# A change to a kernel

A Trainium2 kernel in raw Bass. Each change is traced through the code before it is run; then its result is given, and at the end why.

## The inputs

From the reference program:

~~~python
kernel_name = 'mk_conv_attn_hybrid_d2_conv_nchw256_r2_85c0ba'
~~~

The reference program's inputs, by name, type and shape:

~~~text
x: float32 [4, 128, 32, 32]
L0_conv_Wg: float32 [64, 128]
L0_conv_bg: float32 [64]
L0_conv_Wt: float32 [64, 128]
L0_conv_bt: float32 [64]
L0_conv_Wp: float32 [64, 128]
L0_conv_bp: float32 [64]
L0_conv_Wo: float32 [128, 64]
L0_conv_bo: float32 [128]
L1_attn_Wcq: float32 [128, 48]
L1_attn_q_norm_w: float32 [48]
L1_attn_Wq_nope: float32 [48, 512]
L1_attn_Wq_rope: float32 [48, 512]
L1_attn_Wckv: float32 [128, 32]
L1_attn_kv_norm_w: float32 [32]
L1_attn_Wk_nope: float32 [32, 512]
L1_attn_Wv: float32 [32, 512]
L1_attn_Wk_rope: float32 [128, 32]
L1_attn_W_imp: float32 [128, 1]
L1_attn_Wsel_k: float32 [128, 1024]
L1_attn_Wsel_v: float32 [128, 512]
L1_attn_Wwin_k: float32 [128, 1024]
L1_attn_Wwin_v: float32 [128, 512]
L1_attn_Wgate: float32 [128, 3]
L1_attn_Wproj: float32 [512, 128]
L1_ffn_router_w: float32 [8, 128]
L1_ffn_w1: float32 [8, 341, 128]
L1_ffn_w2: float32 [8, 128, 341]
L1_ffn_w3: float32 [8, 341, 128]
~~~

## The kernel

This version passes the check below. Parts that the changes do not touch are left out, as marked.

~~~python
from contextlib import ExitStack
import numpy as np
import concourse.bass as bass
from concourse import mybir
F32 = mybir.dt.float32
F32R = mybir.dt.float32r
BF16 = mybir.dt.bfloat16
ALU = mybir.AluOpType
ACT = mybir.ActivationFunctionType
AX = mybir.AxisListType.X
P = 128
B, C, T = 4, 128, 1024
NT = T // P
CH = 512
NC = T // CH
# ... lines 16 to 18 left out
NG = NH // HG
HP = HG // 2
NOPE, HALF = 32, 16
HD = NOPE + 2 * HALF
VD = 32
NW, RW = HP * NOPE, HP * HALF
KEEP, WINDOW = 256, 64
SCALE = 1.0 / 8.0
NE, HID = 8, 341
# ... lines 28 to 39 left out
NSIDE = NH // HP
def program(nc, d, out):
    with ExitStack() as top:
# ... lines 43 to 48 left out
        d = dict(d, wvp=kept("wvp", (NG, P, C)), qh=kept("qh", (B, NG, 6, P, T)), kwh=kept("kwh", (B, NG, 4, P, T)),
                 ksh=kept("ksh", (B, NG, 4, P, KEEP)), vwh=kept("vwh", (B, NT, P, NH * VD)),
                 vsh=kept("vsh", (B, KEEP // P, P, NH * VD)), k1ah=kept("k1ah", (B, P, T)),
# ... lines 52 to 64 left out
def heads_part(nc, d, ps, ident, eps, sb):
# ... lines 66 to 71 left out
    m.before = sb("before", [P, P])
    m.below = sb("below", [P, P])
    m.ones = sb("ones", [P, P])
    m.iota = sb("iota", [P, KEEP])
# ... lines 76 to 98 left out
    m.selh = sb("selh", [C, KEEP], F32R)
    m.sell = sb("sell", [C, KEEP], F32R)
# ... lines 101 to 106 left out
    m.rope = sb("rope", [P, 2, CH])
    m.vals = sb("vals", [P, 2, CH])
    m.x = sb("x", [C, T])
    arena = sb("arena", [P, 12 * T])
# ... lines 111 to 124 left out
def weights_and_constants(nc, m, d):
# ... lines 126 to 139 left out
    with nc.Block() as block:
        consts = [(sqn, "wqn_t"), (kblk, "wk_t"), (vblk, "wv_t"), (wpr, "wproj"), (m.ident, "ident"),
                  (m.cos, "cos"), (m.sin, "sin"), (m.cos_t, "cos_t"), (m.sin_t, "sin_t"),
                  (m.before, "before"), (m.below, "below"), (m.iota, "iota"), (m.earlier, "tie"), (m.wt2, "wt2"),
# ... lines 144 to 157 left out
        def _(dve):
# ... lines 159 to 165 left out
            for n, (hi, lo, raw) in enumerate(splits):
                dve.wait_ge(s["s_high"], n + 1)
                dve.tensor_tensor(lo, raw, hi.bitcast(F32), ALU.subtract).then_inc(s["s_low"], 1)
# ... lines 169 to 176 left out
        def _(act):
            act.wait_ge(s["s_raw"], 16 * len(splits))
            for hi, lo, raw in splits:
                act.copy(hi, raw).then_inc(s["s_high"], 1)
# ... lines 181 to 185 left out
            for g in range(NG):
                pe.matmul(m.ps[0:QR2, 0, g * P:(g + 1) * P], sqn[:, g, :], kblk[:, g, :], start=True, stop=True)
                mm = pe.matmul(m.ps[:, 1, g * P:(g + 1) * P], vblk[:, g, :], wpr[:, g, :], start=True, stop=True)
            mm.then_inc(s["s_mm"], 1)
    phase_end(nc, s)
    stack.close()
def in_order(engine, sem):
    done = [0]
    def run(ins):
        done[0] += 1
        ins.then_inc(sem, 1)
        engine.wait_ge(sem, done[0])
    return run
def each_tile(col, n):
    return col.unsqueeze(2).to_broadcast([P, col.shape[1], n])
def each_token(row, n):
    return row.unsqueeze(1).to_broadcast([P, n, row.shape[1]])
def fills(b, kind, g, c):
    return [("fill", b, kind, g, c, comp) for comp in (("rope", "rot", "nope", "abs") if kind == "q" else ("rope", "rot", "nope"))]
def nonlocal_steps(b):
    units = NC * NT
    todo = [("proj", b, c) for c in range(NC)] + [("va", b)] + [("approx", b, t) for t in range(NT)] + [("turn", b)]
    todo += [("score", b, 0), ("score", b, 1)]
    for u in range(units):
        todo += [("value", b, u)] + ([("score", b, u + 2)] if u + 2 < units else [])
        if u % NT == NT - 1:
            todo.append(("y", b, u // NT))
    todo += [("wo", b, c) for c in range(NC)] + [("kept", b, "t2")] + ([("load", b + 1)] if b + 1 < B else [])
    return todo + [("tokens", b, k) for k in range(2)] + [("stats", b)] + [("turnx", b, k) for k in range(2)] + \
        [("pa", b, k) for k in range(2)]
def early_steps(b):
# ... lines 217 to 226 stand in the diff
        last = job
        if vals:
            todo.append(("vals", b) + vals.pop(0))
# ... lines 230 to 236 stand in the diff
    total, whole = max(sum(map(cost, one)), 0.1), sum(map(cost, other))
    todo, spent, given, at = [], 0.0, 0.0, 0
    for step in one:
        todo.append(step)
        spent += cost(step)
        while at < len(other) and given <= whole * spent / total:
            todo.append(other[at])
            given += cost(other[at])
            at += 1
    return todo + other[at:]
def phase_steps():
    keys = [("k", g, c) for g in range(NG) for c in range(NC)]
# ... lines 249 to 271 stand in the diff
    def __init__(self, m):
        sm = m.small
        self.x, self.y = m.x, m.tokf[0:CI, 2 * T:3 * T]
        self.va = m.tokf[:, T:2 * T].rearrange("p (t n) -> p t n", t=NT)
        self.th_a, self.ph_a, self.th_b, self.ph_b = m.scr[:, 0, :], m.scr[:, 1, :], m.th_b[:], m.k1b[:]
        self.negm, self.mrow, self.rden = sm[:, 0:NT], m.mrow, m.rden
        self.t_tok = m.rawqf[:, 0:T]
        self.xn = m.rawqf[:, T:2 * T]
        self.pa = m.rawqf[:, 2 * T:2 * T + NT * A_N].rearrange("p (t n) -> p t n", t=NT)
        pa = self.pa
        self.mv = sm[:, 16:32].rearrange("p (t n) -> p t n", t=NT)
        self.std, self.rstd = sm[:, 32:40], sm[:, 40:48]
        self.st = sm[:, 48:96].rearrange("p (t n) -> p t n", t=NT)
        self.cq, self.ckv, self.kr = pa[:, :, A_CQ:A_KV], pa[:, :, A_KV:A_KR], pa[:, :, A_KR:A_IMP]
        self.imp, self.gate = pa[:, :, A_IMP], pa[:, :, A_GATE:A_N]
        self.ssq, self.rms, self.rrms = sm[:, 96:112], sm[:, 112:128], sm[:, 128:144]
        self.gsum, self.gexp, self.gnm, self.gtot = sm[:, 144:147], sm[:, 148:151], sm[:, 152:153], sm[:, 153:154]
        self.grec = sm[:, 154:155]
        self.cnt = sm[:, 160:192].rearrange("p (t n) -> p t n", t=NT)
        self.earlier = m.obuf[:, 3 * T - NT * NT:3 * T].rearrange("p (a b) -> p a b", a=NT)
        self.xh, self.xl = m.scr[:, 0, :], m.scr[:, 1, :]
        self.rank, self.kept, self.far, self.pos = sm[:, 192:200], sm[:, 200:208], sm[:, 208:216], sm[:, 216:224]
        self.k1tok = m.obuf[:, 0:T].rearrange("p (t n) -> p t n", t=NT)
        self.cqn = m.cqn
        self.tmp = m.obuf[:, 2 * T:2 * T + NT * QR].rearrange("p (t n) -> p t n", t=NT)
        self.ro = m.tokf[:, 0:6 * P].rearrange("p (k t n) -> p k t n", k=6, t=NT)
        self.junk = [m.tokf[:, k * T:(k + 1) * T] for k in range(2)]
        self.score = m.tokf[:, 2 * T:3 * T]
        self.spread = m.tokf[:, 3 * T:4 * T].rearrange("p (t n) -> p t n", t=NT)
        self.spare = [[x[:, 1 - k, :] for x in (m.xnh, m.xnl)] for k in range(2)]
    def onehot(self, b, t):
        half, at = divmod(t, NT // 2)
        return self.spare[b % 2][half][:, at * KEEP:(at + 1) * KEEP]
# ... lines 305 to 309 left out
HEAD_SEMS = "fill_ready emptied_dve emptied_act hi_done added lo_done t2_kept k1_kept "
def nonlocal_tensor(pe, m, s, step):
    e, ps, b = m.views, m.ps, step[1]
    kind = step[0]
# ... lines 314 to 342 left out
    elif kind == "score":
# ... lines 344 to 383 left out
def nonlocal_scalar(act, m, s, step):
    e, ps, b = m.views, m.ps, step[1]
    kind = step[0]
# ... lines 387 to 393 left out
    elif kind == "score":
# ... lines 395 to 413 left out
def nonlocal_vector(dve, m, s, step):
    e, ps, b = m.views, m.ps, step[1]
    kind = step[0]
# ... lines 417 to 434 left out
    elif kind == "approx":
# ... lines 436 to 438 left out
        dve.tensor_reduce(e.negm[:, t:t + 1], ps[:, k:k + 2, :].rearrange("p a n -> p (a n)"), AX, ALU.max,
# ... lines 440 to 445 left out
    elif kind == "y":
# ... lines 447 to 451 left out
        dve.tensor_tensor(e.y[:, cc], ps[0:CI, 2 + c, :], e.rden[0:CI, :], ALU.mult).then_inc(s["chain_y"], 1)
# ... lines 453 to 462 left out
    elif kind == "stats":
# ... lines 464 to 467 left out
        for t in range(NT):
            ins = dve.bn_aggr(e.mv[:, t, :], e.st[:, t, :])
        ins.then_inc(s["chain_n"], 1)
# ... lines 471 to 474 left out
        for t in range(NT):
            dve.tensor_scalar(e.xn[:, t * P:(t + 1) * P], e.t_tok[:, t * P:(t + 1) * P], e.mv[:, t, 0:1],
                              e.rstd[:, t:t + 1], ALU.subtract, ALU.mult).then_inc(s["xn_done"], 1)
# ... lines 478 to 488 left out
def early_tensor(pe, m, s, b, name):
# ... lines 490 to 502 left out
    elif name == "key":
# ... lines 504 to 508 left out
    elif name == "spread":
        pe.wait_ge(s["spread_done"], b + 1)
        for t in range(NT):
            mm = pe.transpose(ps[:, 2 + t // 4, (t % 4) * P:(t % 4 + 1) * P], e.spread[:, t, :], m.ident[:])
        mm.then_inc(s["turned"], 1)
    elif name == "place":
# ... lines 515 to 518 left out
    elif name == "gather":
        pe.wait_ge(s["onehot_done"], NT * (b + 1))
        pe.wait_ge(s["xn_lo"], b + 1)
        for t in range(NT):
            for k, x in enumerate((e.xh, e.xl)):
                mm = pe.matmul(ps[:, 3, 0:KEEP], x[:, t * P:(t + 1) * P],
# ... lines 525 to 527 left out
def early_scalar(act, m, s, b, name):
# ... lines 529 to 541 left out
    elif name == "key":
# ... lines 543 to 550 left out
    elif name == "spread":
        act.copy(e.xh, e.xn).then_inc(s["xn_hi"], 1)
        act.wait_ge(s["turned"], b + 1)
        for k in range(2):
            act.copy(e.score[:, k * CH:(k + 1) * CH], ps[:, 2 + k, :]).then_inc(s["score_done"], 1)
    elif name == "gather":
        act.wait_ge(s["gathered"], b + 1)
        act.copy(m.selh[:], ps[:, 3, 0:KEEP]).then_inc(s["selh_done"], 1)
def early_vector(dve, m, s, run, b, name, t):
    e, ps = m.views, m.ps
    if name == "squares":
        dve.wait_ge(s["pa_copied"], 2 * (b + 1))
        run(dve.tensor_tensor(e.tmp, e.cq, e.cq, ALU.mult))
        dve.tensor_reduce(e.ssq[:, 0:NT], e.tmp, AX, ALU.add).then_inc(s["ssq_done"], 1)
        dve.wait_ge(s["ssq_done"], 2 * b + 1)
        run(dve.tensor_tensor(e.tmp[:, :, 0:KVR], e.ckv, e.ckv, ALU.mult))
        dve.tensor_reduce(e.ssq[:, NT:2 * NT], e.tmp[:, :, 0:KVR], AX, ALU.add).then_inc(s["ssq_done"], 1)
        dve.tensor_copy(e.spread, e.imp.unsqueeze(2).to_broadcast([P, NT, P])).then_inc(s["spread_done"], 1)
        dve.wait_ge(s["gate_sum"], b + 1)
        run(dve.tensor_reduce(e.gnm, ps[:, 0, 0:3], AX, ALU.max, negate=True))
        dve.tensor_scalar(e.gsum, ps[:, 0, 0:3], e.gnm, None, ALU.add).then_inc(s["gate_diff"], 1)
    elif name == "latents":
        dve.wait_ge(s["rms_done"], 2 * (b + 1))
        run(dve.reciprocal(e.rrms, e.rms))
        run(dve.tensor_tensor(e.tmp, e.cq, each_tile(e.rrms[:, 0:NT], QR), ALU.mult))
        dve.tensor_tensor(e.cqn[:, :, 0:QR], e.tmp, each_token(m.qnw[:], NT), ALU.mult)
        dve.tensor_tensor(e.cqn[:, :, CQ2:QR2], e.tmp, each_token(m.qnw[:], NT), ALU.mult).then_inc(s["cqn_done"], 1)
    elif name == "low":
# ... lines 579 to 583 left out
    elif name == "chosen":
        dve.wait_ge(s["selh_done"], b + 1)
        dve.tensor_tensor(m.sell[:], ps[:, 3, 0:KEEP], m.selh[:].bitcast(F32), ALU.subtract)\
            .then_inc(s["sell_done"], 1)
    elif name == "key":
        if b > 0:
            dve.wait_ge(s["k1_kept"], 64 * b)
        run(dve.tensor_tensor(m.v1[:], e.ckv, each_tile(e.rrms[:, NT:2 * NT], KVR), ALU.mult))
        dve.tensor_tensor(m.v1[:], m.v1[:], each_token(m.kvnw[:], NT), ALU.mult).then_inc(s["v1_done"], 1)
        dve.wait_ge(s["v1_done"], b + 1)
        run(dve.tensor_scalar(e.kr, e.kr, 1.0 / NH, None, ALU.mult))
        ro = e.ro
        xr, xi = e.kr[:, :, 0:HALF], e.kr[:, :, HALF:2 * HALF]
        dve.tensor_tensor(ro[:, 0], xr, m.cos[:], ALU.mult)
        dve.tensor_tensor(ro[:, 1], xi, m.sin[:], ALU.mult)
        dve.tensor_tensor(ro[:, 2], xr, m.sin[:], ALU.mult)
        run(dve.tensor_tensor(ro[:, 3], xi, m.cos[:], ALU.mult))
        dve.tensor_tensor(ro[:, 4], ro[:, 0], ro[:, 1], ALU.subtract)
        run(dve.tensor_tensor(ro[:, 5], ro[:, 2], ro[:, 3], ALU.add))
        pieces = ((0, KVR, m.v1[:]), (NOPE, HALF, ro[:, 4]), (NOPE + HALF, HALF, ro[:, 5]))
        for at, n, src in pieces:
            ins = dve.tensor_copy(e.k1tok[:, :, at:at + n].bitcast(F32R), src)
        run(ins)
        for at, n, src in pieces:
            ins = dve.tensor_tensor(e.k1tok[:, :, HD + at:HD + at + n].bitcast(F32R), src, e.k1tok[:, :, at:at + n],
                                    ALU.subtract)
        ins.then_inc(s["k1_done"], 1)
        dve.wait_ge(s["gate_exp"], b + 1)
        run(dve.tensor_reduce(e.gtot, e.gexp, AX, ALU.add))
        run(dve.reciprocal(e.grec, e.gtot))
        dve.tensor_scalar(m.gates[:], e.gexp, e.grec, None, ALU.mult).then_inc(s["gates_done"], 1)
        run(dve.memset(e.cnt, 0.0))
    elif name == "count":
        if t == 0:
            dve.wait_ge(s["score_done"], 2 * (b + 1))
            dve.wait_ge(s["k1_done"], b + 1)
        own, junk = e.imp[:, t:t + 1], e.junk[t % 2]
        lo, hi = t * P, (t + 1) * P
        if t > 0:
            dve.tensor_scalar(junk[:, 0:lo], e.score[:, 0:lo], own, None, ALU.is_ge, ALU.add,
                              accum_out=e.cnt[:, t, 0:1])
# ... lines 625 to 634 stand in the diff
        dve.wait_ge(s["kept_done"], b + 1)
        run(dve.tensor_scalar(e.far, e.kept, -4.0 * T, 4.0 * T, ALU.mult, ALU.add))
    elif name == "gather":
        dve.wait_ge(s["pos_summed"], b + 1)
        totals = ps[:, 2, NT:2 * NT].unsqueeze(1).to_broadcast([P, NT, NT])
        run(dve.tensor_tensor(e.earlier, totals, m.earlier[:], ALU.mult))
        run(dve.tensor_reduce(e.pos, e.earlier, AX, ALU.add))
        run(dve.tensor_tensor(e.pos, e.pos, e.far, ALU.add))
        run(dve.tensor_tensor(e.pos, ps[:, 2, 0:NT], e.pos, ALU.add))
        for t in range(NT):
            dve.tensor_scalar(e.onehot(b, t), m.iota[:], e.pos[:, t:t + 1], None, ALU.is_equal)\
                .then_inc(s["onehot_done"], 1)
def phase_block(nc, m, kept):
    ps, d = m.ps, m.d
    stack = ExitStack()
    s = open_sems(nc, stack, NONLOCAL_SEMS + EARLY_SEMS + HEAD_SEMS + " ".join("pair_stored%d" % k for k in range(PAIRS)) +
                  " vals_stored0 vals_stored1")
    def width(kind):
        return KEEP if kind == "s" else CH
    def pair(n, kind):
        return m.pairs[:, n % PAIRS, 0, 0:width(kind)], m.pairs[:, n % PAIRS, 1, 0:width(kind)]
    with nc.Block() as block:
        @block.sync
        def _(sp):
            for step in STEPS:
                b = step[1]
                if step[0] == "load":
                    sp.wait_ge(s["t2_done"], NC * b)
                    sp.dma_start(m.x[:], d["x_next"][b - 1]).then_inc(s["x_loaded"], 16)
                elif step[0] == "va":
                    sp.wait_ge(s["hi_ready"], 4 * (b + 1))
                    sp.dma_start(m.th_b[0:64, :].bitcast(F32), m.scr[0:64, 0, :].bitcast(F32)).then_inc(s["th_moved"], 16)
                elif step[0] == "turn":
                    sp.wait_ge(s["mrow_done"], b + 1)
                    sp.dma_start(m.th_b[64:65, :].bitcast(F32), m.mrow).then_inc(s["mrow_moved"], 16)
                elif step[0] == "kept" and step[2] == "t2":
                    sp.wait_ge(s["t2_done"], NC * (b + 1))
                    sp.dma_start(kept[b].t2, m.t2[:]).then_inc(s["t2_kept"], 16)
                elif step[0] == "kept":
                    sp.wait_ge(s["k1_copied"], 2 * (b + 1))
                    sp.dma_start(kept[b].k1a, m.k1a[:].bitcast(F32)).then_inc(s["k1_kept"], 16)
                    sp.dma_start(kept[b].k1b, m.k1b[0:HD].bitcast(F32)).then_inc(s["k1_kept"], 16)
                    sp.wait_ge(s["v1_done"], b + 1)
# ... lines 678 to 693 stand in the diff
                                 m.pairs[:, n % PAIRS, :, 0:w].bitcast(F32)).then_inc(s["pair_stored%d" % (n % PAIRS)], 16)
                elif step[0] == "vals":
                    n = VALS.index(step)
                    sp.wait_ge(s["emptied_act"], n + 1)
                    dst = kept[b].vw if step[2] == "w" else kept[b].vs
                    sp.dma_start(dst[step[3]], m.vals[:, n % 2, :]).then_inc(s["vals_stored%d" % (n % 2)], 16)
            for k in range(PAIRS):
                sp.wait_ge(s["pair_stored%d" % k], 16 * len(range(k, len(HALVES_OF), PAIRS)))
            for k in range(2):
                sp.wait_ge(s["vals_stored%d" % k], 16 * len(range(k, len(VALS), 2)))
            sp.wait_ge(s["t2_kept"], 16 * B)
            sp.wait_ge(s["k1_kept"], 64 * B)
            sp.wait_ge(s["x_loaded"], 16 * (B - 1))
            sp.wait_ge(s["th_moved"], 16 * B)
            sp.wait_ge(s["mrow_moved"], 16 * B)
        @block.tensor
        def _(pe):
            for step in STEPS:
                b = step[1]
                if step[0] == "early":
                    early_tensor(pe, m, s, b, step[2])
                    continue
                if step not in FILLS:
                    nonlocal_tensor(pe, m, s, step)
                    continue
                n = FILLS.index(step)
                if n >= BANKS:
# ... lines 721 to 727 stand in the diff
                else:
                    pe.wait_ge(s["xnl_done"], 2 * (b + 1))
                normal = (m.xnh[:, b % 2], m.xnl[:, b % 2])
                if step[0] == "vals":
                    x, w = (normal, m.wv) if step[2] == "w" else ((m.selh, m.sell), m.wsv)
                    tt = slice(step[3] * P, (step[3] + 1) * P)
                    pe.matmul(bank, x[0][:, tt], w[0][:], start=True, stop=False)
                    pe.matmul(bank, x[1][:, tt], w[0][:], start=False, stop=False)
                    mm = pe.matmul(bank, x[0][:, tt], w[1][:], start=False, stop=True)
                elif step[2] == "q":
                    _, _, _, g, c, comp = step
                    k, cc = ("rope", "rot", "nope", "abs").index(comp), slice(c * CH, (c + 1) * CH)
                    pe.wait_ge(s["cq_lo"], 2 * (b + 1))
                    pe.matmul(bank, m.wq_a[:, g, k, :], m.cqs[0:QR2, cc], start=True, stop=False)
                    mm = pe.matmul(bank, m.wq_b[:, g, k, :], m.cqs[0:QR2, cc], start=False, stop=True)
                else:
                    _, _, kind, g, c, comp = step
                    k, cc = ("rope", "rot", "nope").index(comp), slice(c * CH, c * CH + width(kind))
                    x, w = (normal, m.wk) if kind == "k" else ((m.selh, m.sell), m.ws)
                    bank = bank[:, 0:width(kind)]
                    pe.matmul(bank, w[0][:, g, k, :], x[0][:, cc], start=True, stop=False)
                    pe.matmul(bank, w[0][:, g, k, :], x[1][:, cc], start=False, stop=False)
                    mm = pe.matmul(bank, w[1][:, g, k, :], x[0][:, cc], start=False, stop=True)
                mm.then_inc(s["fill_ready"], 1)
        @block.scalar
        def _(act):
            for step in STEPS:
                if step[0] == "early":
                    early_scalar(act, m, s, step[1], step[2])
                elif step[0] == "vals":
                    n, v = FILLS.index(step), VALS.index(step)
                    act.wait_ge(s["fill_ready"], n + 1)
                    if v >= 2:
                        act.wait_ge(s["vals_stored%d" % (v % 2)], 16 * (v // 2))
                    act.copy(m.vals[:, v % 2, :], ps[:, 4 + n % BANKS, :]).then_inc(s["emptied_act"], 1)
                elif step in HALVES_OF:
                    n = HALVES_OF.index(step)
                    if n >= PAIRS:
                        act.wait_ge(s["pair_stored%d" % (n % PAIRS)], 16 * (n // PAIRS))
                    hi, lo = pair(n, step[2])
                    if step[0] == "round":
                        j = ADDS.index(("add",) + step[1:])
                        act.wait_ge(s["added"], j + 1)
                        act.copy(hi, m.rope[:, j % 2, 0:width(step[2])]).then_inc(s["hi_done"], 1)
                    else:
# ... lines 773 to 779 stand in the diff
            for step in STEPS:
                if step[0] == "early" and step[2] == "place":
                    pool.wait_ge(s["xn_hi"], step[1] + 1)
                    pool.tensor_tensor(m.views.xl, m.views.xn, m.views.xh.bitcast(F32), ALU.subtract)\
                        .then_inc(s["xn_lo"], 1)
                elif step[0] == "add":
# ... lines 786 to 792 stand in the diff
                                       ALU.add).then_inc(s["added"], 1)
                elif step[0] == "round":
                    n = HALVES_OF.index(step)
                    j = ADDS.index(("add",) + step[1:])
                    hi, lo = pair(n, step[2])
                    pool.wait_ge(s["hi_done"], n + 1)
                    pool.tensor_tensor(lo, m.rope[:, j % 2, 0:width(step[2])], hi.bitcast(F32), ALU.subtract)\
                        .then_inc(s["lo_done"], 1)
        @block.vector
        def _(dve):
            run = in_order(dve, s["chain"])
# ... lines 804 to 823 stand in the diff
                    ins.then_inc(s["emptied_dve"], 1)
                else:
                    nonlocal_vector(dve, m, s, step)
    phase_end(nc, s)
    stack.close()
def units():
    found = []
    for br, c in SUMS:
        for j in range(KEEP // P if br == 1 else NT):
            q0, q1 = c * CH, (c + 1) * CH
            if br != 1:
                q0 = max(q0, j * P)
            if br == 2:
                q1 = min(q1, j * P + WN)
            if q0 < q1:
                found.append((br, c, j, q0, q1 - q0))
    return found
SUMS = [(1, 0), (2, 0), (1, 1), (2, 1), (0, 0), (0, 1)]
UNITS = units()
LAST = [max(u for u, x in enumerate(UNITS) if x[:2] == k) for k in SUMS]
LOCAL = LAST[3] + 1
SCORES = 3
SPARES = 3
PIECES = 2
PROBS = 4
def preparation(side):
    max0 = [("max0", side, h, i, part) for h in range(HP) for i in range(NT) for part in range(1 + (i >= NT // 2))]
    max1, max2 = [[(kind, side, h, k) for h in range(HP) for k in range(NT // 2)] for kind in ("max1", "max2")]
    todo = max2 + max1[:3] + [("rows", side, 2)] + max1[3:] + max0[:3] + [("rows", side, 1)] + max0[3:]
    return todo + [("whole", side, 0)]
def exact_pass(w):
    todo, pieces = [], []
    if w % 2 == 0 and w > 0:
        pieces = [("divide", w - 1, len(SUMS) - 1, piece) for piece in range(PIECES)] + [("proj", w - 1, 1)]
    for u in range(len(UNITS) + 1):
        if u < len(UNITS):
            todo.append(("scores", w, u))
        ready = range(u - 2, u) if u >= 2 and u % 2 == 0 else range(u - 1, u) if u == len(UNITS) else ()
        for done in ready:
            todo.append(("products", w, done))
        for done in ready:
            if done in LAST:
                k = LAST.index(done)
                todo.append(("sum", w, k))
                if w % 2 == 1 and (k < len(SUMS) - 1 or w == NSIDE - 1):
                    pieces += [("divide", w, k, piece) for piece in range(PIECES)]
                    if SUMS[k][0] == 0:
                        pieces.append(("proj", w, SUMS[k][1]))
        todo += pieces[:1]
        pieces = pieces[1:]
    return todo + pieces
def window(w, prepare):
    exact = exact_pass(w)
    units_of = [x for x in exact if x[0] == "scores"]
    total = sum(UNITS[x[2]][4] for x in units_of)
    todo, seen, at = [], 0, 0
    for x in exact:
        todo.append(x)
        if x in units_of:
            seen += UNITS[x[2]][4]
            n = len(prepare) * seen // total
            todo += prepare[at:n]
            at = n
    return todo + prepare[at:]
class Plan:
    def __init__(self, steps, sides, loads):
        self.steps, self.sides, self.loads = steps, sides, loads
        self.fills = self.of(("max0", "max1", "max2", "rows", "proj"))
    def of(self, kinds):
        return [x for x in self.steps if x[0] in kinds]
    def up_to(self, kind, side):
        return max(n for n, x in enumerate(self.fills) if x[0] == kind and x[1] == side) + 1
    def count(self, *step):
        return self.of((step[0],)).index(step) + 1
    def loaded(self, which, side):
        return sum(x == which and y <= side and y % 2 == side % 2 for x, y in self.loads)
    def nth(self, side):
        return self.sides.index(side)
def block_plan(last):
    sides = [k for k in range(1, NSIDE + 1) if k < NSIDE or not last]
    steps = []
    for w in range(NSIDE):
        steps += window(w, preparation(w + 1) if w + 1 in sides else [])
        if w + 1 in sides:
            steps.append(("rows", w + 1, 0))
    loads = [x for w in range(NSIDE) for x in (("whole", w + 1), ("local", w + 2)) if x[1] < NSIDE or not last]
# ... lines 910 to 913 left out
def attention_part(nc, d, ps, ident, eps, sb):
# ... lines 915 to 930 left out
    m.ksa, m.ksb = [sb(n + "_s", [P, 2, HP, KEEP], F32R) for n in ("ksa", "ksb")]
# ... lines 932 to 934 left out
    m.vs = sb("vs_s", [P, 2, KEEP // P, NW])
# ... lines 936 to 979 left out
def turns(nc, m, plan, cur, nxt):
    ps = m.ps
    stack = ExitStack()
    s = open_sems(nc, stack, "t2_loaded gates_loaded stored near0 near1 keys0 keys1 far0 far1 late0 late1 "
                             "rows0 rows1 rows2 fill_ready emptied scores_ready exp_done products_done "
# ... lines 985 to 988 left out
    def two(x, side):
        return x[HP * NOPE * (side % 2):HP * NOPE * (side % 2 + 1)].rearrange("(h r) n -> r h n", h=HP)
    with nc.Block() as block:
        @block.sync
        def _(sp):
            def local(side):
                k, src = side % 2, cur if side < NSIDE else nxt
                g, own = side % NSIDE // 2, side % NSIDE
                if side >= 2 and cur is not None:
                    sp.wait_ge(s["products_done"], len(UNITS) * (side - 2) + LOCAL)
                near, keys = s["near%d" % k], s["keys%d" % k]
                for at, comp in ((0, 2), (32, 4), (64, 3), (96, 5)):
                    sp.dma_start(m.qa[at:at + 32, k].bitcast(F32), two(src.q[g, comp], side)).then_inc(near, 16)
                for at, comp in ((0, 0), (32, 2), (64, 0), (96, 2)):
                    sp.dma_start(m.kwa[at:at + 32, k].bitcast(F32), two(src.kw[g, comp], side)).then_inc(near, 16)
                for at, comp in ((0, 0), (32, 2), (64, 0), (96, 2)):
                    sp.dma_start(m.ksa[at:at + 32, k].bitcast(F32), two(src.ks[g, comp], side)).then_inc(keys, 16)
                for at, comp in ((0, 2), (32, 4)):
                    sp.dma_start(m.qb[at:at + 32, k].bitcast(F32), two(src.q[g, comp], side)).then_inc(keys, 16)
                for at, comp in ((0, 1), (32, 3)):
                    sp.dma_start(m.kwb[at:at + 32, k].bitcast(F32), two(src.kw[g, comp], side)).then_inc(keys, 16)
                    sp.dma_start(m.ksb[at:at + 32, k].bitcast(F32), two(src.ks[g, comp], side)).then_inc(keys, 16)
                vv = slice(NW * own, NW * (own + 1))
                sp.dma_start(m.vw[:, k], src.vw[:, :, vv].rearrange("t p n -> p t n")).then_inc(s["late%d" % k], 16)
                sp.dma_start(m.vs[:, k], src.vs[:, :, vv].rearrange("t p n -> p t n")).then_inc(s["late%d" % k], 16)
            def whole(side):
# ... lines 1015 to 1019 left out
                for at, comp in ((0, 0), (32, 4), (64, 1), (96, 5)):
                    sp.dma_start(m.q1a[at:at + 32, k].bitcast(F32), two(src.q[g, comp], side)).then_inc(far, 16)
                sp.dma_start(m.k1a[:, k].bitcast(F32), src.k1a).then_inc(far, 16)
                for at, comp in ((0, 0), (32, 4)):
                    sp.dma_start(m.q1b[at:at + 32, k].bitcast(F32), two(src.q[g, comp], side)).then_inc(late, 16)
                sp.dma_start(m.k1b[0:HD, k].bitcast(F32), src.k1b).then_inc(late, 16)
                sp.dma_start(m.v1[:, k].rearrange("p t n -> p (t n)"), src.v1).then_inc(late, 16)
            def row(side, br):
                nth = plan.nth(side)
                sp.wait_ge(s["emptied"], plan.fills.index(("rows", side, br)) + 1)
# ... lines 1030 to 1044 left out
            if cur is not None:
                for c in range(NC):
                    cc = slice(c * CH, (c + 1) * CH)
                    sp.wait_ge(s["emptied"], plan.fills.index(("proj", NSIDE - 1, c)) + 1)
# ... lines 1049 to 1052 left out
            for k in range(2):
                n_local = sum(x == "local" and side % 2 == k for x, side in plan.loads)
                n_whole = sum(x == "whole" and side % 2 == k for x, side in plan.loads)
                sp.wait_ge(s["near%d" % k], 16 * NEAR * n_local)
                sp.wait_ge(s["keys%d" % k], 16 * KEYS * n_local)
# ... lines 1058 to 1060 left out
        def _(pe):
            waited = set()
            def once(name, count):
                if count > 0 and (name, count) not in waited:
                    waited.add((name, count))
                    pe.wait_ge(s[name], count)
            def fill(n, kind, side, *a):
# ... lines 1068 to 1079 left out
                elif kind == "max1":
                    h, pair = a
                    once("near%d" % k, 16 * NEAR * plan.loaded("local", side))
                    once("keys%d" % k, 16 * KEYS * plan.loaded("local", side))
                    for i in range(2):
                        t = 2 * pair + i
                        mm = pe.matmul(bank[:, i * KEEP:(i + 1) * KEEP], m.qa[:, k, h, t * P:(t + 1) * P],
                                       m.ksa[:, k, h, :], start=True, stop=True)
                elif kind == "max2":
                    h, pair = a
                    once("near%d" % k, 16 * NEAR * plan.loaded("local", side))
                    for i in range(2):
                        t = 2 * pair + i
                        k0 = max(0, t * P - WINDOW)
                        pe.matmul(bank[:, i * KEEP:i * KEEP + WN], m.qa[:, k, h, t * P:(t + 1) * P],
                                  m.kwa[:, k, h, k0:k0 + WN], start=True, stop=True, skip_group_check=True)
                        mm = pe.matmul(bank[:, i * KEEP:i * KEEP + WN], m.ident_bf[:],
# ... lines 1097 to 1104 left out
                elif kind == "proj":
                    c, g = a[0], side // 2
                    cc = slice(c * CH, (c + 1) * CH)
                    pe.wait_ge(s["divided"], plan.count("divide", side, SUMS.index((0, c)), PIECES - 1))
# ... lines 1109 to 1111 left out
                mm.then_inc(s["fill_ready"], 1)
            def scores(side, u):
                br, c, j, q0, w = UNITS[u]
                k = side % 2
                if side > 0:
# ... lines 1117 to 1119 left out
                    else:
                        once("keys%d" % k, 16 * KEYS * plan.loaded("local", side))
# ... lines 1122 to 1146 left out
            def products(side, u):
                br, c, j, q0, w = UNITS[u]
                n = side * len(UNITS) + u
                k = side * len(SUMS) + SUMS.index((br, c))
# ... lines 1151 to 1167 left out
            for step in plan.steps:
# ... lines 1169 to 1172 left out
                elif step in plan.fills:
                    fill(n, *step)
                    n += 1
        @block.scalar
        def _(act):
            if cur is not None:
                act.wait_ge(s["gates_loaded"], 16)
            for step in plan.steps:
# ... lines 1181 to 1191 left out
                if kind == "sum":
# ... lines 1193 to 1196 left out
                    if side % 2 == 0 and side > 0:
                        act.wait_ge(s["fill_ready"], plan.fills.index(("proj", side - 1, c)) + 1)
# ... lines 1199 to 1202 left out
        def _(pool):
            for step in plan.of(("divide",)):
# ... lines 1205 to 1208 left out
                nth = plan.count(*step)
                o = m.products[:, br, cc]
                pool.wait_ge(s["inverse_done"], nth)
                pool.tensor_tensor(o, o, m.sums[:, br, cc], ALU.mult).then_inc(s["divided"], 1)
# ... lines 1213 to 1216 left out
        def _(dve):
# ... lines 1218 to 1220 left out
            for step in plan.steps:
                kind, side = step[:2]
                if kind == "whole":
                    dve.wait_ge(s["emptied"], plan.up_to("max0", side))
                    dve.tensor_reduce(negs[0], partial, AX, ALU.max, negate=True).then_inc(s["max_done"], 1)
# ... lines 1226 to 1232 left out
                if step not in plan.fills:
# ... lines 1234 to 1236 left out
                dve.wait_ge(s["fill_ready"], n)
                if kind == "max0":
                    _, _, h, i, part = step
                    w = min((part + 1) * CH, (i + 1) * P) - part * CH
                    ins = dve.tensor_reduce(partial[:, h, i, part:part + 1], bank[:, 0:w], AX, ALU.max)
                elif kind in ("max1", "max2"):
                    _, _, h, pair = step
                    w = KEEP if kind == "max1" else WN
                    at = h * NT + 2 * pair
                    ins = dve.tensor_reduce(negs[1 if kind == "max1" else 2][:, at:at + 2],
                                            bank.rearrange("p (i n) -> p i n", i=2)[:, :, 0:w], AX, ALU.max,
                                            negate=True)
                elif kind == "rows":
# ... lines 1250 to 1252 left out
                    ins = dve.tensor_copy(m.mrows[:, br, :].bitcast(F32R), bank[0:HP * NT, 0:P])
                else:
                    cc = slice(step[2] * CH, (step[2] + 1) * CH)
                    ins = dve.tensor_tensor(m.t2[:, cc], m.t2[:, cc], bank, ALU.add)
                ins.then_inc(s["emptied"], 1)
    phase_end(nc, s)
    stack.close()
TILES_OF = B * T // P
PAIRS_OF = 2 * TILES_OF
SLOTS = PAIRS_OF + NE - 1
# ... lines 1263 to 1282 left out
def route_block(nc, m, d, t2_dram, sb):
# ... lines 1284 to 1291 left out
    before = sb("before_b", [P, P], F32)
# ... lines 1293 to 1299 left out
    pr, gt, rank, pos, prior, other_prior = [sb(n, [P, TILES_OF, NE], F32)
                                             for n in ("pr", "gt", "rank", "pos", "prior", "prior2")]
    chosen = sb("chosen", [P, 3, TILES_OF, NE], F32)
    more = sb("more", [P, TILES_OF, NE * NE], F32)
    same = sb("same", [P, TILES_OF, NE * NE], F32)
    count = sb("count", [P, 4, NE], F32)
    above = sb("above", [P, SLOTS, NE], F32)
# ... lines 1307 to 1315 left out
    with nc.Block() as block:
# ... lines 1317 to 1333 left out
        def _(pe):
# ... lines 1335 to 1357 left out
            pe.matmul(ps[:, 5, 0:TILES_OF * NE], before[:], flat(chosen[:, 2]), start=True, stop=True)
            pe.matmul(ps[:, 6, 0:TILES_OF * NE], ones[:], flat(chosen[:, 2]), start=True, stop=True)\
                .then_inc(s["counted"], 1)
        @block.scalar
        def _(act):
# ... lines 1363 to 1376 left out
            for k, (hi, lo) in enumerate((m.w1, m.w3)):
                act.copy(hi[:].rearrange("p e n -> p (e n)"), raw[k][:]).then_inc(s["w_hi"], 1)
# ... lines 1379 to 1401 left out
        def _(dve):
# ... lines 1403 to 1411 left out
            for b in range(B):
# ... lines 1413 to 1415 left out
                for t in range(NT * b, NT * (b + 1)):
                    dve.tensor_scalar(xe[0][:, t, 0:P], m.t_tok[:, t, :], mv[:, t, 0:1], rstd[:, t:t + 1], ALU.subtract,
                                      ALU.mult).then_inc(s["xn_done"], 1)
            dve.wait_ge(s["logits_done"], 1)
            lg = ps[:, 4, 0:TILES_OF * NE].rearrange("p (t e) -> p t e", t=TILES_OF)
            run(dve.tensor_reduce(top[:], lg, AX, ALU.max))
            dve.tensor_tensor(pr[:], lg, each_tile(top[:], NE), ALU.subtract).then_inc(s["shifted"], 1)
            dve.wait_ge(s["exp_done"], 1)
            run(dve.tensor_reduce(tot[:], pr[:], AX, ALU.add))
            run(dve.reciprocal(inv[:], tot[:]))
            run(dve.tensor_tensor(pr[:], pr[:], each_tile(inv[:], NE), ALU.mult))
            other = pr[:].unsqueeze(2).to_broadcast([P, TILES_OF, NE, NE])
            own = pr[:].unsqueeze(3).to_broadcast([P, TILES_OF, NE, NE])
            four = lambda x: x[:].rearrange("p t (a b) -> p t a b", a=NE)
            dve.tensor_tensor(four(more), other, own, ALU.is_gt)
            run(dve.tensor_tensor(four(same), other, own, ALU.is_equal))
            dve.wait_ge(s["small_loaded"], 16 * 6)
            run(dve.tensor_tensor(same[:], same[:], each_token(tie[:].rearrange("p a b -> p (a b)"), TILES_OF), ALU.mult))
            run(dve.tensor_tensor(more[:], more[:], same[:], ALU.add))
            run(dve.tensor_reduce(rank[:], four(more), AX, ALU.add))
            run(dve.tensor_scalar(chosen[:, 2], rank[:], 1.5, None, ALU.is_lt))
            for k in range(2):
                dve.tensor_scalar(chosen[:, k], rank[:], float(k), None, ALU.is_equal)
            run(dve.tensor_tensor(gt[:], pr[:], chosen[:, 2], ALU.mult))
            dve.tensor_reduce(tot[:], gt[:], AX, ALU.add).then_inc(s["chosen_done"], 1)
# ... lines 1441 to 1443 left out
            run(dve.tensor_tensor(gt[:], gt[:], each_tile(inv[:], NE), ALU.mult))
# ... lines 1445 to 1453 left out
            tiles, base, end, start = [count[:, k, :] for k in range(4)]
            by_step = more[:, 0:NE, 0:TILES_OF]
            run(dve.tensor_tensor(by_step, all_.unsqueeze(2).to_broadcast([P, NE, TILES_OF]), each_token(steps[:], NE),
                                  ALU.is_gt))
            run(dve.tensor_reduce(tiles, by_step, AX, ALU.add))
            square = same[:, 0, :].rearrange("p (a b) -> p a b", a=NE)
            run(dve.tensor_tensor(square, tiles.unsqueeze(1).to_broadcast([P, NE, NE]), tie[:], ALU.mult))
            run(dve.tensor_reduce(base, square, AX, ALU.add))
            dve.tensor_scalar(start, base, float(P), None, ALU.mult)
            run(dve.tensor_tensor(end, base, tiles, ALU.add))
# ... lines 1464 to 1466 left out
            for k in range(2):
                run(dve.tensor_tensor(picked[k], chosen[:, k], pos[:], ALU.mult))
                run(dve.tensor_reduce(slot[:, k, :], picked[k], AX, ALU.add))
            dve.tensor_copy(where[:], slot[:]).then_inc(s["placed"], 1)
            gated = [same[:, :, k * NE:(k + 1) * NE] for k in range(2)]
            for k in range(2):
                run(dve.tensor_tensor(gated[k], chosen[:, k], gt[:], ALU.mult))
                run(dve.tensor_reduce(m.gate[:, k, :], gated[k], AX, ALU.add))
            run(dve.tensor_tensor(above[:], places[:].unsqueeze(2).to_broadcast([P, SLOTS, NE]), each_token(end, SLOTS),
                                  ALU.is_ge))
            run(dve.tensor_reduce(owner_f[:], above[:], AX, ALU.add))
            run(dve.tensor_scalar(owner_f[:], owner_f[:], float(NE - 1), None, ALU.min))
            run(dve.tensor_copy(m.owner[:], owner_f[:]))
            for k, (hi, lo) in enumerate((m.w1, m.w3)):
                dve.wait_ge(s["w_hi"], k + 1)
                dve.tensor_tensor(lo[:].rearrange("p e n -> p (e n)"), raw[k][:],
                                  hi[:].rearrange("p e n -> p (e n)").bitcast(F32), ALU.subtract)
# ... lines 1484 to 1488 left out
def experts_block(nc, m, out, sb):
# ... lines 1490 to 1507 left out
    def tiles(g):
# ... lines 1509 to 1511 left out
    with nc.Block() as block:
        @block.sync
        def _(sp):
            for g in range(loads):
                if g >= 3:
                    last = tiles(g - 3)[-1]
                    for k in range(4):
                        sp.wait_ge(s["put%d" % k], 16 * puts_before(last + 1, k))
                n = len(tiles(g))
# ... lines 1521 to 1538 left out
        def _(pe):
            def turn_x(g):
# ... lines 1541 to 1543 left out
                for i in range(len(tiles(g))):
# ... lines 1545 to 1602 left out
        def _(act):
            def upper(g):
                n = len(tiles(g)) * P
# ... lines 1606 to 1643 left out
        def _(dve):
            def lower(g):
                n = len(tiles(g)) * P
# ... lines 1647 to 1649 left out
            def middle(i):
# ... lines 1651 to 1654 left out
                dve.tensor_tensor(m.mid[:, i % 2, :], ps[:, 2 + i % 2, 0:HIDP], m.act_s[:, i % 2, :], ALU.mult)\
                    .then_inc(s["mid_done"], 1)
            def low(i):
                dve.wait_ge(s["hi_done"], i + 1)
                for n, kk in ((P, slice(0, (KH - 1) * P)), (LAST_ROWS, slice((KH - 1) * P, KH * P))):
                    ins = dve.tensor_tensor(m.hl[0:n, i % 2, kk], ps[0:n, 4 + i % 2, kk], m.hh[0:n, i % 2, kk].bitcast(F32),
                                            ALU.subtract)
                ins.then_inc(s["lo_done"], 1)
# ... lines 1663 to 1671 left out
            for i in range(SLOTS + 2):
# ... lines 1673 to 1676 left out
                if 1 <= i <= SLOTS:
                    low(i - 1)
                if i >= 2:
                    result(i - 2)
            for t in range(TILES_OF):
                if t % GROUP == 0:
                    dve.wait_ge(s["got%d" % (t // GROUP)], 32)
                dve.scalar_tensor_tensor(out=m.done[:, t, :], in0=m.back[:, 0, t, :], scalar=m.gate[:, 0, t:t + 1],
                                         in1=m.t_tok[:, t, :], op0=ALU.mult, op1=ALU.add).then_inc(s["half_done"], 1)
                dve.wait_ge(s["half_done"], SLOTS + t + 1)
                dve.scalar_tensor_tensor(out=m.done[:, t, :], in0=m.back[:, 1, t, :], scalar=m.gate[:, 1, t:t + 1],
                                         in1=m.done[:, t, :], op0=ALU.mult, op1=ALU.add).then_inc(s["added"], 1)
    phase_end(nc, s)
    stack.close()
def kernel(**inputs):
# ... lines 1692 to 1713 left out
    arrays["below"] = (b < a).astype(np.float32)
    arrays["iota"] = np.broadcast_to(np.arange(KEEP, dtype=np.float32), (P, KEEP))
# ... lines 1716 to 1735 left out
    for name, x in (("wk", a_["Wwin_k"]), ("ws", a_["Wsel_k"])):
        x = x.reshape(C, NH, HD)
        nope, rope = x[:, :, :NOPE].reshape(C, -1), x[:, :, NOPE:].reshape(C, -1)
        arrays[name] = np.concatenate([by_head(rope), swap(rope), by_head(nope)], axis=2)
# ... lines 1740 to 1757 left out
~~~

## The check

Each version is built for the chip and then run in the instruction-level simulator with its race detector on. The run must end, and the outputs must be finite and agree with the reference within bounds. A version can fail by a data race, a semaphore race, a deadlock, NaN or inf, wrong values, a read of memory that it has not written, or a refusal by the build. The simulator fills memory that was never written with NaN and refuses most reads of bytes that still belong to an earlier tile.

## Change 1, to the kernel above

~~~diff
--- before.py
+++ after.py
@@ -217,10 +217,15 @@
     names = ["squares", "spread", "latents", "low", "key"]
     return [("early", b, name, 0) for name in names] + [("early", b, "count", t) for t in range(NT)] + \
         [("kept", b, "k1")] + [("early", b, name, 0) for name in ("place", "gather", "chosen")]
-def head_steps(b, jobs, vals, last):
+def head_steps(b, jobs, vals, last, halves):
     todo = []
     for n, job in enumerate(jobs):
-        todo += fills(b, *job)
+        for x in fills(b, *job):
+            todo.append(x)
+            if halves:
+                todo.append(halves.pop(0))
+            if x[5] in ("nope", "abs"):
+                halves.append(("low",) + x[1:])
         todo.append(("add", b) + job)
         if last:
             todo.append(("round", b) + last)
@@ -230,7 +235,7 @@
     return todo + [("vals", b) + x for x in vals], last
 COST = {"proj": 3.0, "va": 2.0, "approx": 1.2, "turn": 2.0, "score": 0.5, "value": 0.9, "y": 1.0, "wo": 2.0, "tokens": 1.0,
         "stats": 6.0, "turnx": 1.5, "pa": 1.5, "fill": 0.7, "vals": 0.7, "squares": 3.0, "spread": 1.0, "latents": 2.5,
-        "low": 2.0, "key": 12.0, "count": 2.6, "place": 5.0, "gather": 8.0, "chosen": 1.0}
+        "low": 2.0, "key": 12.0, "count": 1.8, "place": 5.0, "gather": 8.0, "chosen": 1.0}
 def cost(step):
     return COST.get(step[2] if step[0] == "early" else step[0], 0.0)
 def merged(one, other):
@@ -249,23 +254,25 @@
     rest = [("q", g, c) for g in range(NG) for c in range(NC)] + [("s", g, 0) for g in range(NG)]
     todo = nonlocal_steps(0)
     for b in range(B):
-        one, last = head_steps(b, keys[:KEYS_EARLY], [("w", t) for t in range(NT)], None)
-        two, last = head_steps(b, keys[KEYS_EARLY:] + rest, [("s", t) for t in range(KEEP // P)], last)
-        two.append(("round", b) + last)
+        halves = []
+        one, last = head_steps(b, keys[:KEYS_EARLY], [("w", t) for t in range(NT)], None, halves)
+        two, last = head_steps(b, keys[KEYS_EARLY:] + rest, [("s", t) for t in range(KEEP // P)], last, halves)
+        two += [("round", b) + last] + halves
         todo += merged(early_steps(b), one)
         todo += merged(nonlocal_steps(b + 1), two) if b + 1 < B else two
     return todo
-KEYS_EARLY = 5
+KEYS_EARLY = 7
 STEPS = phase_steps()
 FILLS = [x for x in STEPS if x[0] in ("fill", "vals")]
 HALVES_OF = [x for x in STEPS if x[0] == "round" or x[0] == "fill" and x[5] in ("nope", "abs")]
 ADDS = [x for x in STEPS if x[0] == "add"]
+LEFT = [x for x in STEPS if x[0] == "low" or x[0] == "fill" and x[5] in ("rope", "rot")]
 VALS = [x for x in STEPS if x[0] == "vals"]
 BANKS = 4
 def by_act(n):
     return sum(x[0] == "vals" for x in FILLS[:n])
-def by_dve(n):
-    return sum(x[0] == "fill" for x in FILLS[:n])
+def by_dve(fill):
+    return LEFT.index(fill if fill in LEFT else ("low",) + fill[1:]) + 1
 def by_pool(n):
     return sum(x[0] == "round" for x in HALVES_OF[:n])
 class Views:
@@ -625,10 +632,15 @@
         if t < NT - 1:
             dve.tensor_scalar(junk[:, hi:T], e.score[:, hi:T], own, None, ALU.is_gt, ALU.add,
                               accum_out=e.cnt[:, t, 1:2])
-        dve.scalar_tensor_tensor(out=e.spread[:, t, :], in0=e.score[:, lo:hi], scalar=own, in1=m.below[:],
-                                 op0=ALU.is_equal, op1=ALU.mult, accum_out=e.cnt[:, t, 3:4])
-        run(dve.tensor_scalar(junk[:, lo:hi], e.score[:, lo:hi], own, None, ALU.is_gt, ALU.add,
-                              accum_out=e.cnt[:, t, 2:3]))
+        if t < NT - 1:
+            return
+        tiles = e.score.rearrange("p (t n) -> p t n", t=NT)
+        above = e.junk[1].rearrange("p (t n) -> p t n", t=NT)
+        run(dve.tensor_tensor(e.spread, tiles, each_tile(e.imp, P), ALU.is_equal))
+        run(dve.tensor_tensor(e.spread, e.spread, each_token(m.below[:], NT), ALU.mult))
+        run(dve.tensor_tensor(above, tiles, each_tile(e.imp, P), ALU.is_gt))
+        run(dve.tensor_tensor(e.spread, e.spread, above, ALU.add))
+        run(dve.tensor_reduce(e.cnt[:, :, 2], e.spread, AX, ALU.add))
     elif name == "place":
         run(dve.tensor_reduce(e.rank, e.cnt, AX, ALU.add))
         dve.tensor_scalar(e.kept, e.rank, float(KEEP), None, ALU.is_lt).then_inc(s["kept_done"], 1)
@@ -678,16 +690,17 @@
                     sp.dma_start(kept[b].v1, m.v1[:].rearrange("p t n -> p (t n)")).then_inc(s["k1_kept"], 16)
                     sp.wait_ge(s["gates_done"], b + 1)
                     sp.dma_start(kept[b].gates, m.gates[:]).then_inc(s["k1_kept"], 16)
-                elif step in HALVES_OF:
-                    n = HALVES_OF.index(step)
+                elif step[0] in ("low", "round"):
                     if step[0] == "round":
+                        n = HALVES_OF.index(step)
                         _, _, kind, g, c = step
                         k = 4 if kind == "q" else 2
                         sp.wait_ge(s["lo_done"], by_pool(n + 1))
                     else:
+                        n = HALVES_OF.index(("fill",) + step[1:])
                         _, _, kind, g, c, comp = step
                         k = 2 if comp == "nope" and kind == "q" else 0
-                        sp.wait_ge(s["emptied_dve"], by_dve(FILLS.index(step) + 1))
+                        sp.wait_ge(s["emptied_dve"], by_dve(step))
                     dst = {"q": kept[b].q, "k": kept[b].kw, "s": kept[b].ks}[kind]
                     w = width(kind)
                     sp.dma_start(dst[g, k:k + 2, :, c * CH:c * CH + w].rearrange("a p n -> p a n").bitcast(F32),
@@ -721,7 +734,7 @@
                     if FILLS[n - BANKS][0] == "vals":
                         pe.wait_ge(s["emptied_act"], by_act(n - BANKS + 1))
                     else:
-                        pe.wait_ge(s["emptied_dve"], by_dve(n - BANKS + 1))
+                        pe.wait_ge(s["emptied_dve"], by_dve(FILLS[n - BANKS]))
                 bank = ps[:, 4 + n % BANKS, :]
                 if step[2] == "s":
                     pe.wait_ge(s["sell_done"], b + 1)
@@ -773,7 +786,7 @@
                         f = FILLS.index(step)
                         act.wait_ge(s["fill_ready"], f + 1)
                         act.copy(hi, ps[:, 4 + f % BANKS, 0:width(step[2])]).then_inc(s["hi_done"], 1)
-                elif step[0] not in ("fill", "add"):
+                elif step[0] not in ("fill", "low", "add"):
                     nonlocal_scalar(act, m, s, step)
         @block.gpsimd
         def _(pool):
@@ -786,7 +799,7 @@
                     j = ADDS.index(step)
                     _, b, kind, g, c = step
                     w = width(kind)
-                    pool.wait_ge(s["emptied_dve"], by_dve(FILLS.index(("fill", b, kind, g, c, "rot")) + 1))
+                    pool.wait_ge(s["emptied_dve"], by_dve(("fill", b, kind, g, c, "rot")))
                     if j >= 2:
                         pool.wait_ge(s["lo_done"], j - 1)
                     pool.tensor_tensor(m.rope[:, j % 2, 0:w], m.turned[:, j % 2, 0, 0:w], m.turned[:, j % 2, 1, 0:w],
@@ -804,20 +817,20 @@
             for step in STEPS:
                 if step[0] == "early":
                     early_vector(dve, m, s, run, *step[1:])
-                elif step[0] == "fill":
+                elif step in LEFT:
                     _, b, kind, g, c, comp = step
-                    n = FILLS.index(step)
+                    n = FILLS.index(("fill",) + step[1:])
                     w = width(kind)
                     bank = ps[:, 4 + n % BANKS, 0:w]
-                    dve.wait_ge(s["fill_ready"], n + 1)
                     if comp in ("rope", "rot"):
+                        dve.wait_ge(s["fill_ready"], n + 1)
                         j = ADDS.index(("add", b, kind, g, c))
                         if j >= 2 and comp == "rope":
                             dve.wait_ge(s["added"], j - 1)
                         table = (m.cos_t if comp == "rope" else m.sin_t)[:, c * CH:c * CH + w]
                         ins = dve.tensor_tensor(m.turned[:, j % 2, int(comp == "rot"), 0:w], bank, table, ALU.mult)
                     else:
-                        k = HALVES_OF.index(step)
+                        k = HALVES_OF.index(("fill",) + step[1:])
                         hi, lo = pair(k, kind)
                         dve.wait_ge(s["hi_done"], k + 1)
                         ins = dve.tensor_tensor(lo, bank, hi.bitcast(F32), ALU.subtract)
~~~

### Trace

1. Hunks in order.
 - `head_steps` emits a separate `("low", ...)` step for each nope/abs half, one fill later.
 - `COST["count"]` becomes 1.8.
 - `halves` is carried from `one` into `two`, and what remains is appended after the last round.
 - `KEYS_EARLY` goes from 5 to 7.
 - `LEFT` lists the DVE increments of `emptied_dve`, and `by_dve` indexes it.
 - `count` loses its per-tile `run`. The diagonal part becomes five whole-tile DVE operations at t = 7, on `e.spread`, `junk[1]` and `cnt[:, :, 2]`.
 - SP stores nope/abs halves at "low". PE and Pool use the new `by_dve`. ACT skips "low". DVE splits its branch.

2. Sizes. `NH * VD` fills 512 columns with VD = 32, so NH = 16. `two` takes two slices of `HP * NOPE` rows from 128, so HP = 2, NG = 4 and there are 8 key jobs. `one` has 7 jobs and 8 "w" vals. `two` has 1 k, 8 q and 4 s jobs, with 2 "s" vals.

3. Does `LEFT` match the order of increments? DVE walks `STEPS` and, for `step in LEFT`, ends with `ins.then_inc(s["emptied_dve"], 1)`. Each rope, rot and low increments once, in that order, and `by_dve` returns index + 1. A nope fill maps to its "low". The nope/abs fill step itself now reaches `nonlocal_vector`, as "add" and "round" already do. The printed branches there name none of these kinds.

4. PE bank reuse. For k jobs: rope 0, rot 1, nope 2, vals 3, rope 4, low(2), rot 5, nope 6. Nope 6 shares bank 6 with nope 2 and waits for low(2), which DVE performs after rope 4. PE issued rope 4 earlier, so there is no cycle. At the end of `one`: nope m, vals m+1, leftover vals m+2, then `two` gives rope m+3, low(m), rot m+4. Rot m+4 takes m's bank and needs low(m), which precedes it. With q jobs, nope is followed by abs, low(nope), next rope, low(abs), again within four fills. The bank wait closes.

5. The `fill_ready` wait is dropped for "low". DVE waits `hi_done >= k + 1`. ACT increments it in `HALVES_OF` order, each time after its own `act.wait_ge(s["fill_ready"], f + 1)`. So the matmul and the ACT read of the bank are both before the DVE read. PE overwrites the bank only after the low's increment.

6. Pair slots. ACT waits `pair_stored` for entry n - PAIRS. In the middle, low(m) comes before half m+2 in step order. At the end of `two`: nope m, round m+1, round m+2, low(m). A cycle there would need PAIRS below 3: with PAIRS = 2, ACT's round m+2 would wait for a store that SP places after round m+2's own store. For PAIRS of 3 or more the awaited store is earlier. The PAIRS constant is in left-out lines, so nothing is concluded. SP's final totals still count every half once: rounds at "round", the others at "low".

7. Pool add waits for the "rot" entry of `LEFT`. Rope precedes it on DVE, so both halves of `turned` are complete. The rope reuse wait on `added` is unchanged.

8. `COST.get` gives step kind "low" 2.0. That only moves the merge. Each list keeps its internal order.

9. New t = 7 operations. Shapes: `tiles`, `e.spread` and `above` are [P, 8, 128]. `each_tile(e.imp, P)` matches, and `each_token(m.below[:], NT)` gives [P, 8, 128]. All are SBUF operands. The sum of (equal × below) + greater equals the old columns 2 and 3 together. Column 3 keeps the memset's 0, so `rank` is the same. PE's transposes read `e.spread` before `turned`, which precedes `score_done`, so overwriting it is ordered. Each of the five operations is under `run`, and `place` reads `cnt` after the last one. Values hold.

10. What went with the removed block: the per-t `run`, which waited on `chain` after every tile. What did it order? `junk = e.junk[t % 2]` is written in full ranges:
 - t = 0: junk[0] columns 128..1023.
 - t = 1: junk[1] columns 0..127 and 256..1023.
 - t = 2: junk[0] columns 0..255 and 384..1023.
 Tile 2 rewrites columns 128..255 and 384..1023 that tile 0 wrote. Likewise t = 3 over t = 1, through t = 7 over t = 5. The `tensor_scalar` calls carry no increment, and for t < 7 the branch does `return`.

11. Could interleaved steps supply the order? Early cost sums to 3 + 1 + 2.5 + 2 + 12 + 14.4 + 5 + 8 + 1 = 48.9. `one` costs 21 × 0.7 + 8 × 0.7 + 6 × 2.0 = 32.3. Two counts therefore let through about 2.4 of cost, roughly two or three steps. For DVE to learn of its own tile-t write from the interleaved steps, a later DVE increment must return through another engine. PE's fill n looks back four fills. Rope j's `added` wait looks back two jobs. ACT's hi copy looks back PAIRS stores. The first two reach further back than the distance from t to t+2, so neither closes it. No interleaved fill calls `run`.

12. Is one queue enough for two overlapping DVE writes? The Trainium skill's VectorE page says a DRAIN separates operations but is a start gap, not a data-visibility fence, and it measures same-engine read-after-write as unsafe. It does not give a rule for write-after-write. The kernel treats such pairs as needing a wait: `run(dve.memset(e.cnt, 0.0))` is waited for before the accumulators overwrite `cnt`; `dve.wait_ge(s["ssq_done"], 2 * b + 1)` stands before `e.tmp` is rewritten; the old diagonal operation wrote `e.spread[:, t, :]`, not the junk columns its neighbour writes. The junk rewrites now have no such wait.

13. The `above` write at t = 7 also overlaps tile 7's junk[1] writes, but the preceding `run` on `e.spread` waits for a later DVE instruction. That pair closes.

14. Weighing. The fill/low split appears consistent, subject to the unseen PAIRS. The open place is the overlapping `junk` writes of tiles 0 and 2, first met in batch 0, which no semaphore orders. The bytes are scrap, so values would not suffer; a detector that asks for ordering between same-engine writes would report a data race. If it accepts queue order for writes, the version passes. The forecast leans to the race.

Verdict before the run: it fails with a data race (chance of passing: 42 in 100).

### Result

The version failed with a data race.

~~~text
RaceCondition: Single-core race (core 0)
WRITE(arena) without proper synchronization with prior op WRITE(arena) which is DVE instruction #109, but this WRITE is only synchronized with DVE instructions through #106.
Prior Instruction I-4783 : DVE TensorScalarPtr wait:S[k1_done]>=1 out=[dt.float32@arena_set+128:[[12288, 128], [1, 896]], dt.float32@small_set+161:[[256, 128], [1, 1]]] in=[dt.float32@arena_set+2176:[[12288, 128], [1, 896]], dt.float32@arena_set+6256:[[12288, 128], [116, 1]]] op0=AluOpType.is_gt reverse0=False op1=AluOpType.add reverse1=False apply_transpose=False is_tensor_scalar_addr=False is_scalar_tensor_tensor=False is_tensor_tensor_scan=False negate_second_output=False 
Current Instruction I-4788 : DVE TensorScalarPtr out=[dt.float32@arena_set:[[12288, 128], [1, 256]], dt.float32@small_set+168:[[256, 128], [1, 1]]] in=[dt.float32@arena_set+2048:[[12288, 128], [1, 256]], dt.float32@arena_set+6488:[[12288, 128], [116, 1]]] op0=AluOpType.is_ge reverse0=False op1=AluOpType.add reverse1=False apply_transpose=False is_tensor_scalar_addr=False is_scalar_tensor_tensor=False is_tensor_tensor_scan=False negate_second_output=False 
~~~

## Trying a fix

Steps 10 and 14 found it. The message's prior I-4783 is tile 0's `is_gt` into junk[0] columns 128 to 1023, DVE #109; current I-4788 is tile 2's `is_ge` into columns 0 to 255, ordered only through #106. A wait two tiles back suffices.

~~~diff
--- before.py
+++ after.py
@@ -315,5 +315,5 @@
 EARLY_SEMS = ("gate_sum gate_diff gate_exp ssq_done rms_done chain cqn_done k1_done cq_turned k1_turned cq_copied "
               "k1_copied cq_lo xn_hi xn_lo spread_done turned score_done kept_done pos_summed onehot_done gathered selh_done sell_done gates_done v1_done ")
-HEAD_SEMS = "fill_ready emptied_dve emptied_act hi_done added lo_done t2_kept k1_kept "
+HEAD_SEMS = "fill_ready emptied_dve emptied_act hi_done added lo_done t2_kept k1_kept tile_counted "
 def nonlocal_tensor(pe, m, s, step):
     e, ps, b = m.views, m.ps, step[1]
@@ -625,4 +625,6 @@
             dve.wait_ge(s["score_done"], 2 * (b + 1))
             dve.wait_ge(s["k1_done"], b + 1)
+        if t >= 2:
+            dve.wait_ge(s["tile_counted"], (NT - 1) * b + t - 1)
         own, junk = e.imp[:, t:t + 1], e.junk[t % 2]
         lo, hi = t * P, (t + 1) * P
@@ -632,5 +634,5 @@
         if t < NT - 1:
             dve.tensor_scalar(junk[:, hi:T], e.score[:, hi:T], own, None, ALU.is_gt, ALU.add,
-                              accum_out=e.cnt[:, t, 1:2])
+                              accum_out=e.cnt[:, t, 1:2]).then_inc(s["tile_counted"], 1)
         if t < NT - 1:
             return
~~~

Tiles 0 to 6 each add one, seven per batch, so tile t waits for 7b + t - 1, which covers tile t - 2 and leaves the neighbouring tile free to overlap. Each awaited increment is earlier on DVE, so the new wait adds no cycle. What remains is one more semaphore and whatever the first race hid: later batches, the delayed low halves and the unseen PAIRS value. The chain waits at t = 7 cover `above`. Chance of passing: 86 in 100.

The patched version passed the check.

The run confirms that one increment a tile and a wait two tiles back close the race in the simulator; the patched version was not run on a chip. The patch cures the fault with real order and gives up only the freedom of a tile to start before the awaited instruction two tiles back has completed. Consecutive tiles stay unordered against each other, and the rest of the change stands. No other printed place needs mending.

## Why change 1 failed

The deciding rule comes from the message: overlapping writes by two DVE instructions still need an observed completion. Before the change, the per-tile `run` on `chain` supplied it.

The wait orders bytes whose values do not matter. The junk outputs are scrap: no printed line reads them, and `above` rewrites `junk[1]` after a `run`. The counts go to separate `cnt` columns and are read after later `run` waits. By the printed code a chip would lose nothing.

The trace in hindsight. Steps 10 and 11 decided it. The costs 48.9, 32.3 and about 2.4 recount correctly.

Step 12 is false in one example: "treats such pairs as needing a wait", citing `ssq_done`. The earlier write of `e.tmp` was already waited for by `run`. The `ssq_done` wait orders the reduction's read of `e.tmp` before the rewrite, a read followed by a write.

Step 5 says that ACT raises `hi_done` each time after a `fill_ready` wait. For a "round" entry the printed wait is `act.wait_ge(s["added"], j + 1)`. The entries that a "low" step waits for are fills, so the step's conclusion stands.

Step 11 names ACT's look-back over PAIRS but tests only the first two paths. Steps 6 and 11 rest on the unprinted PAIRS.

The result settles step 14's doubt: queue order alone is not accepted. The fill and low split stands in the patched version too.

To carry over. When a batching edit removes a per-iteration wait on one engine, list every buffer that the iterations rotate through, scratch outputs of accumulating instructions included, and check that a wait still separates the overlapping writes.
